# A change to a kernel

A Trainium2 kernel in raw Bass. Each change is traced through the code before it is run; then its result is given, and at the end why.

## The reference

~~~python
import numpy as np
import jax
import jax.numpy as jnp
def _softmax(x, axis=-1):
    return jax.nn.softmax(x, axis=axis)
def _gelu(x):
    return jax.nn.gelu(x, approximate=True)
def _silu(x):
    return jax.nn.silu(x)
def _sigmoid(x):
    return jax.nn.sigmoid(x)
def _layernorm(x, axis=-1, eps=1e-05):
    m = jnp.mean(x, axis=axis, keepdims=True)
    v = jnp.var(x, axis=axis, keepdims=True)
    return (x - m) / jnp.sqrt(v + eps)
def _scatter_add(tgt, idx, src, axis=0):
    return tgt.at[idx].add(src)
def _segment_sum(src, seg, n):
    return jax.ops.segment_sum(src, seg, n)
kernel_name = 'mk_adj_preln_d1_adj_r2_30725a'
def setup_inputs(seed: int=0):
    np.random.seed(seed)
    _w = jnp.asarray
    def _rec_inputs():
        import jax
        import jax.numpy as jnp
        _gk = jax.random.key(seed)
        x = -0.0005207 + 1.001 * jax.random.normal(jax.random.fold_in(_gk, 1), (8192, 128), jnp.float32)
        _a = jax.random.bernoulli(jax.random.fold_in(_gk, 2), 0.00195312, (8192, 8192))
        _a = jnp.logical_or(_a, jnp.swapaxes(_a, -1, -2))
        _a = jnp.logical_or(_a, jnp.eye(8192, dtype=bool))
        _af = _a.astype(jnp.float32)
        _af = _af * jax.random.uniform(jax.random.fold_in(_gk, 3), (8192, 8192), jnp.float32, 0.05, 1)
        adj = _af
        return (x, adj)
    x, adj = _rec_inputs()
    def _L0_gnn_setup():
        import jax, jax.numpy as jnp
        import numpy as np
        ALPHA = 0.1
        N, F = (8192, 128)
        key = jax.random.key(seed)
        k1, k2, k3 = jax.random.split(key, 3)
        x = jax.random.normal(k1, (N, F), dtype=jnp.float32)
        adj = jax.random.uniform(k2, (N, N), dtype=jnp.float32)
        h = jax.random.normal(k3, (N, F), dtype=jnp.float32)
        return {'x': x, 'adj': adj, 'h': h}
    _L0_gnn_all = _L0_gnn_setup()
    _L0_gnn_in = {k: v for k, v in _L0_gnn_all.items() if k in ('h',)}
    del _L0_gnn_all
    return {'x': x, 'adj': adj, 'L0_gnn_h': _L0_gnn_in['h']}
def reference(x, adj, L0_gnn_h):
    import jax
    import jax.numpy as jnp
    def _L0_gnn_ref(x, adj, h):
        import jax, jax.numpy as jnp
        import numpy as np
        ALPHA = 0.1
        N, F = (8192, 128)
        return (1.0 - ALPHA) * (adj @ x) + ALPHA * h
    h = jnp.maximum(_layernorm(x, axis=-1), 0.0)
    x = x + _L0_gnn_ref(h, adj, L0_gnn_h)
    return x
_drawn_inputs = setup_inputs
def setup_inputs(seed=0):
    import zlib
    import numpy as np
    out = dict(_drawn_inputs(seed))
    spreads = {}
    factors = {'L0_gnn_h': 3.787}
    for name, (base, spread) in spreads.items():
        noise = np.random.default_rng([zlib.crc32(name.encode()), seed]).standard_normal(out[name].shape)
        drawn = base * np.exp(spread * noise) if base else spread * noise
        out[name] = jnp.asarray(drawn.astype(out[name].dtype))
    for name, factor in factors.items():
        out[name] = (out[name] * factor).astype(out[name].dtype)
    return out
~~~

## The kernel

This version passes the check below.

~~~python
from contextlib import ExitStack
import concourse.bass as bass
from concourse import mybir
N, F = 8192, 128
P = 128
BLOCKS = N // P
SEG = 512
CHUNKS = N // SEG
QUAD = 4
PIECE = QUAD * SEG
ALPHA = 0.1
EPS = 1e-5
WIDE = 8
QUADS = WIDE // QUAD
WIDE_PIECES = BLOCKS * QUADS
TALL_PIECES = BLOCKS // QUAD
PIECES = WIDE_PIECES + (CHUNKS - WIDE) * TALL_PIECES
NATIVE_BLOCKS = 1
NATIVE = NATIVE_BLOCKS * QUADS
RAW_SLOTS, SPLIT_SLOTS = 6, 3
EARLY, EARLY_LOW = 24, 20
PARTS = {_q: 2 for _q in range(EARLY)}
LOW_PARTS = {_q: 2 for _q in range(EARLY_LOW)}
PART = PIECE // 2
FINE = range(NATIVE, 14)
BY_SCALAR = [(0, 1), (1, 1)]
UNIT = 4
UNITS = BLOCKS // UNIT
X_RING, H_RING = 6, 4
GROUPS = [(0, 1), (1, UNIT)] + [(_b, _b + UNIT) for _b in range(UNIT, BLOCKS, UNIT)]
LOAD_X_AT = {7: 2}
STATS_AT, AGGREGATE_AT, SHIFT_AT = {7: [8, 9], 8: [10, 11]}, {8: 3}, {NATIVE: 2, 10: 3}
SCALE_AT, HIGH_H_AT, LOW_H_AT = {3: (1, 0), 4: (1, 1), 12: (2, 0), 13: (2, 1)}, {5: 1, 14: 2}, {6: 1, 15: 2}
for _u in range(3, UNITS):
    _d = UNIT * QUADS * _u - 11
    LOAD_X_AT[_d] = _u
    for _k in range(UNIT):
        STATS_AT[_d + _k] = [_u * UNIT + _k]
    AGGREGATE_AT[_d + 4] = SHIFT_AT[_d + 5] = _u + 1
    SCALE_AT[_d + 7], SCALE_AT[_d + 8] = (_u, 0), (_u, 1)
    HIGH_H_AT[_d + 9] = LOW_H_AT[_d + 10] = _u
FINISH = [(0, WIDE_PIECES), (1, WIDE_PIECES + 3)]
for _j in range(1, CHUNKS - WIDE):
    FINISH.append((WIDE + _j - 1, WIDE_PIECES + TALL_PIECES * _j + 1))
    if _j + 1 < WIDE:
        FINISH.append((_j + 1, WIDE_PIECES + TALL_PIECES * _j + 8))
FINISH.append((CHUNKS - 1, PIECES))
FINISH_AT = {at: n for n, (_, at) in enumerate(FINISH)}
TURN_OF = {c: n for n, (c, _) in enumerate(FINISH)}
RES_RING = 8
RES_LOAD_AT, RES_SUM_AT = {}, {}
for _n, (_, _at) in enumerate(FINISH):
    RES_LOAD_AT[44 + 10 * _n if _n < RES_RING else _at - 9] = _n
    RES_SUM_AT[45 + 10 * _n if _n < RES_RING else _at - 8] = _n
WARM_UP = 18
def parts(q):
    n = PARTS.get(q, 1)
    width = PIECE // n
    return [(i, slice(i * width, (i + 1) * width)) for i in range(n)]
def ends(q, halves):
    if q in FINE:
        return [2, 3, 4]
    return [2, 4] if q in halves else [4]
def steps(q, halves):
    begin = 0
    for end in ends(q, halves):
        yield begin * PARTS.get(q, 1) // QUAD, slice(begin * SEG, end * SEG)
        begin = end
def steps_through(q, halves, seg=QUAD - 1):
    own = next(i for i, end in enumerate(ends(q, halves)) if seg < end) + 1
    return sum(len(ends(k, halves)) for k in range(NATIVE, q)) + own
def part_of(q, seg):
    return seg * PARTS.get(q, 1) // QUAD
def pieces_of_chunk(c):
    if c < WIDE:
        return WIDE_PIECES - QUADS + c // QUAD + 1
    return WIDE_PIECES + (c - WIDE + 1) * TALL_PIECES
def build(nc, x, adj_early, adj_wide, adj_tall, res, out):
    fp32, fp32r, bf16 = mybir.dt.float32, mybir.dt.float32r, mybir.dt.bfloat16
    ALU = mybir.AluOpType
    ACT = mybir.ActivationFunctionType
    ctx = ExitStack()
    with ctx:
        def sb(name, shape, dt=fp32):
            return ctx.enter_context(nc.sbuf_tensor(name, shape, dt))
        def sem(name):
            return ctx.enter_context(nc.semaphore(name))
        h_hi = sb("h_hi", [P, BLOCKS, F], fp32r)
        h_lo = sb("h_lo", [P, BLOCKS, F], fp32r)
        raw = sb("raw", [P, RAW_SLOTS, PIECE])
        a_hi = sb("a_hi", [P, SPLIT_SLOTS, PIECE], fp32r)
        a_lo = sb("a_lo", [P, SPLIT_SLOTS, PIECE], fp32r)
        x_sb = sb("x_sb", [P, X_RING * UNIT, F])
        h_full = sb("h_full", [P, H_RING * UNIT, F])
        res_sb = sb("res_sb", [P, 2, SEG])
        residual = sb("residual", [P, RES_RING, SEG])
        finished = sb("finished", [P, 2, SEG])
        stats = sb("stats", [P, BLOCKS, 6])
        mean_var = sb("mean_var", [P, BLOCKS, 2])
        var_eps = sb("var_eps", [P, BLOCKS])
        exponent = sb("exponent", [P, UNIT])
        rstd = sb("rstd", [P, BLOCKS])
        shift = sb("shift", [P, BLOCKS])
        warm = sb("warm", [P, SEG // 2], bf16)
        acc = ctx.enter_context(nc.psum_tensor("acc", [P, WIDE, SEG], fp32))
        x_landed = [sem(f"x_landed{n}") for n in range(UNITS + 1)]
        part_landed = [[sem(f"part_landed{s}_{i}") for i in range(2)] for s in range(RAW_SLOTS)]
        raw_landed = [sem(f"raw_landed{s}") for s in range(RAW_SLOTS)]
        res_landed = sem("res_landed")
        stored = [sem(f"stored{s}") for s in range(2)]
        warm_ready = sem("warm_ready")
        exponent_ready = sem("exponent_ready")
        stats_ready = sem("stats_ready")
        mean_var_ready = sem("mean_var_ready")
        var_eps_ready = sem("var_eps_ready")
        rstd_ready = sem("rstd_ready")
        positive_ready = sem("positive_ready")
        scale_ready = sem("scale_ready")
        first_h_ready = sem("first_h_ready")
        h_full_ready = sem("h_full_ready")
        h_hi_ready = sem("h_hi_ready")
        h_lo_ready = sem("h_lo_ready")
        hi_ready = sem("hi_ready")
        lo_ready = sem("lo_ready")
        piece_used = sem("piece_used")
        residual_ready = sem("residual_ready")
        finished_ready = sem("finished_ready")
        def landed_turn(q):
            return sum(1 for k in range(q % RAW_SLOTS, q + 1, RAW_SLOTS) if (k in PARTS) == (q in PARTS))
        def wait_landed(engine, q, i):
            if q in PARTS:
                engine.wait_ge(part_landed[q % RAW_SLOTS][i], 16 * landed_turn(q))
            else:
                engine.wait_ge(raw_landed[q % RAW_SLOTS], 16 * landed_turn(q))
        def load_part(engine, q, i, cols):
            n = PARTS[q]
            at = (i % (n // 2)) * (PIECE // n)
            engine.dma_start(raw[:, q % RAW_SLOTS, cols],
                             adj_early[q, i // (n // 2), :, at:at + PIECE // n]
                             ).then_inc(part_landed[q % RAW_SLOTS][i], 16)
        def in_x(k):
            return k % (X_RING * UNIT)
        def in_h(k):
            return k % (H_RING * UNIT)
        block = ctx.enter_context(nc.Block())
        @block.sync
        def _(sp):
            def load_x(n, a, b):
                if a >= X_RING * UNIT:
                    sp.wait_ge(h_full_ready, a // UNIT - X_RING + 1)
                sp.dma_start(x_sb[:, in_x(a):in_x(a) + b - a, :], x[:, a:b, :]).then_inc(x_landed[n], 16)
            def load_piece(q):
                if q >= RAW_SLOTS + NATIVE:
                    sp.wait_ge(lo_ready, steps_through(q - RAW_SLOTS, LOW_PARTS))
                elif q >= RAW_SLOTS:
                    sp.wait_ge(piece_used, q - RAW_SLOTS + 1)
                if q in PARTS:
                    for i, cols in parts(q):
                        if (q, i) not in BY_SCALAR:
                            load_part(sp, q, i, cols)
                else:
                    source = adj_wide[q - EARLY, :, :] if q < WIDE_PIECES else adj_tall[q - WIDE_PIECES, :, :]
                    sp.dma_start(raw[:, q % RAW_SLOTS, :], source).then_inc(raw_landed[q % RAW_SLOTS], 16)
            def load_residual(n):
                if n:
                    sp.wait_ge(residual_ready, n)
                sp.dma_start(res_sb[:, :, :], res[FINISH[n][0], :, :, :]).then_inc(res_landed, 16)
            def store(n):
                sp.wait_ge(finished_ready, n + 1)
                sp.dma_start(out[FINISH[n][0], :, :], finished[:, n % 2, :]).then_inc(stored[n % 2], 16)
            load_x(0, 0, 1)
            for q in range(PIECES):
                if q in LOAD_X_AT:
                    u = LOAD_X_AT[q]
                    load_x(u + 1, u * UNIT, (u + 1) * UNIT)
                load_piece(q)
                if q in RES_LOAD_AT:
                    load_residual(RES_LOAD_AT[q])
                if q - RAW_SLOTS - 1 in FINISH_AT:
                    store(FINISH_AT[q - RAW_SLOTS - 1])
            last = len(FINISH) - 1
            sp.wait_ge(finished_ready, last + 1)
            sp.dma_start(out[FINISH[last][0], :, 0:SEG // 2],
                         finished[:, last % 2, 0:SEG // 2]).then_inc(stored[last % 2], 16)
            sp.wait_ge(finished_ready, last + 2)
            sp.dma_start(out[FINISH[last][0], :, SEG // 2:SEG],
                         finished[:, last % 2, SEG // 2:SEG]).then_inc(stored[last % 2], 16)
            sp.wait_ge(stored[(last + 1) % 2], 16 * ((last + 1) // 2))
            sp.wait_ge(stored[last % 2], 16 * (last // 2 + 2))
        @block.gpsimd
        def _(pool):
            nc.gpsimd.memset(warm[:, :], 0.0).then_inc(warm_ready, 1)
            nc.gpsimd.memset(exponent[:, :], -0.5).then_inc(exponent_ready, 1)
            pool.wait_ge(exponent_ready, 1)
            for g, (a, b) in enumerate(GROUPS):
                pool.wait_ge(var_eps_ready, g + 1)
                nc.gpsimd.tensor_tensor(rstd[:, a:b], var_eps[:, a:b], exponent[:, 0:b - a],
                                        ALU.pow).then_inc(rstd_ready, 1)
        @block.scalar
        def _(act):
            def scale_h(blocks):
                for k in blocks:
                    last = nc.scalar.activation(h_full[:, in_h(k), :], x_sb[:, in_x(k), :], ACT.Relu,
                                                bias=shift[:, k:k + 1], scale=rstd[:, k:k + 1])
                return last
            def high_h(u):
                act.wait_ge(h_full_ready, u + 1)
                a, at = u * UNIT, in_h(u * UNIT)
                nc.scalar.activation(h_hi[:, a:a + UNIT, :], h_full[:, at:at + UNIT, :],
                                     ACT.Copy).then_inc(h_hi_ready, 1)
            def scale_unit(u, half):
                a = u * UNIT + 2 * half
                if half == 0:
                    g = next(g for g, (first, end) in enumerate(GROUPS) if first <= a < end)
                    act.wait_ge(scale_ready, g)
                    if u >= H_RING:
                        act.wait_ge(h_lo_ready, u - H_RING + 1)
                last = scale_h(range(a, a + 2))
                if half == 1:
                    last.then_inc(h_full_ready, 1)
            act.dma_start(x_sb[:, 1:UNIT, :], x[:, 1:UNIT, :]).then_inc(x_landed[1], 16)
            for q, i in BY_SCALAR:
                load_part(act, q, i, dict(parts(q))[i])
            act.dma_start(x_sb[:, UNIT:2 * UNIT, :], x[:, UNIT:2 * UNIT, :]).then_inc(x_landed[2], 16)
            act.wait_ge(scale_ready, 1)
            scale_h(range(1, UNIT)).then_inc(h_full_ready, 1)
            act.wait_ge(first_h_ready, 1)
            high_h(0)
            for q in range(NATIVE, PIECES):
                for i, cols in steps(q, PARTS):
                    wait_landed(act, q, i)
                    if cols.start == 0 and q >= NATIVE + SPLIT_SLOTS:
                        act.wait_ge(piece_used, q - SPLIT_SLOTS + 1)
                    nc.scalar.activation(a_hi[:, q % SPLIT_SLOTS, cols], raw[:, q % RAW_SLOTS, cols],
                                         ACT.Copy).then_inc(hi_ready, 1)
                if q in SCALE_AT:
                    scale_unit(*SCALE_AT[q])
                if q in HIGH_H_AT:
                    high_h(HIGH_H_AT[q])
        @block.vector
        def _(dve):
            def statistics(k):
                return nc.vector.bn_stats(stats[:, k, :], x_sb[:, in_x(k), :])
            def wait_x(k):
                if k % UNIT == 0 and k:
                    dve.wait_ge(x_landed[k // UNIT + 1], 16)
            def aggregate(g):
                a, b = GROUPS[g]
                dve.wait_ge(stats_ready, g + 1)
                for k in range(a, b):
                    last = nc.vector.bn_aggr(mean_var[:, k, :], stats[:, k, :])
                last.then_inc(mean_var_ready, 1)
                dve.wait_ge(mean_var_ready, g + 1)
                nc.vector.tensor_scalar(var_eps[:, a:b], mean_var[:, a:b, 1], EPS, None,
                                        ALU.add).then_inc(var_eps_ready, 1)
            def make_shift(g):
                a, b = GROUPS[g]
                dve.wait_ge(rstd_ready, g + 1)
                nc.vector.scalar_tensor_tensor(out=shift[:, a:b], in0=mean_var[:, a:b, 0], scalar=-1.0,
                                               in1=rstd[:, a:b], op0=ALU.mult,
                                               op1=ALU.mult).then_inc(scale_ready, 1)
            def low_h(u):
                a, at = u * UNIT, in_h(u * UNIT)
                dve.wait_ge(h_hi_ready, u + 1)
                nc.vector.tensor_tensor(h_lo[:, a:a + UNIT, :], h_full[:, at:at + UNIT, :],
                                        h_hi[:, a:a + UNIT, :].bitcast(fp32), ALU.subtract).then_inc(h_lo_ready, 1)
            def low_a(q):
                for _, cols in steps(q, LOW_PARTS):
                    dve.wait_ge(hi_ready, steps_through(q, PARTS, cols.stop // SEG - 1))
                    if cols.start == 0 and q >= NATIVE + SPLIT_SLOTS:
                        dve.wait_ge(piece_used, q - SPLIT_SLOTS + 1)
                    nc.vector.tensor_tensor(a_lo[:, q % SPLIT_SLOTS, cols], raw[:, q % RAW_SLOTS, cols],
                                            a_hi[:, q % SPLIT_SLOTS, cols].bitcast(fp32),
                                            ALU.subtract).then_inc(lo_ready, 1)
            def add_residual(n):
                dve.wait_ge(res_landed, 16 * (n + 1))
                if n >= RES_RING:
                    dve.wait_ge(finished_ready, n - RES_RING + 1)
                nc.vector.scalar_tensor_tensor(out=residual[:, n % RES_RING, :], in0=res_sb[:, 1, :], scalar=ALPHA,
                                               in1=res_sb[:, 0, :], op0=ALU.mult,
                                               op1=ALU.add).then_inc(residual_ready, 1)
            def finish(n, cols):
                c = FINISH[n][0]
                if cols.start == 0:
                    dve.wait_ge(residual_ready, n + 1)
                    dve.wait_ge(piece_used, pieces_of_chunk(c))
                    if n >= 2:
                        dve.wait_ge(stored[n % 2], 16 * (n // 2))
                nc.vector.scalar_tensor_tensor(out=finished[:, n % 2, cols], in0=acc[:, c % WIDE, cols],
                                               scalar=1.0 - ALPHA, in1=residual[:, n % RES_RING, cols],
                                               op0=ALU.mult, op1=ALU.add).then_inc(finished_ready, 1)
            dve.wait_ge(x_landed[0], 16)
            statistics(0).then_inc(stats_ready, 1)
            aggregate(0)
            nc.vector.tensor_scalar(x_sb[:, 0, :], x_sb[:, 0, :], mean_var[:, 0, 0:1], 0.0, ALU.subtract,
                                    ALU.max).then_inc(positive_ready, 1)
            dve.wait_ge(positive_ready, 1)
            dve.wait_ge(rstd_ready, 1)
            nc.vector.tensor_scalar(h_full[:, 0, :], x_sb[:, 0, :], rstd[:, 0:1], None,
                                    ALU.mult).then_inc(first_h_ready, 1)
            dve.wait_ge(x_landed[1], 16)
            for k in range(1, UNIT):
                last = statistics(k)
            last.then_inc(stats_ready, 1)
            aggregate(1)
            make_shift(1)
            low_h(0)
            for k in range(UNIT, 2 * UNIT):
                wait_x(k)
                last = statistics(k)
            last.then_inc(stats_ready, 1)
            aggregate(2)
            for q in range(NATIVE, PIECES):
                low_a(q)
                for k in STATS_AT.get(q, []):
                    wait_x(k)
                    last = statistics(k)
                    if any(k == end - 1 for _, end in GROUPS):
                        last.then_inc(stats_ready, 1)
                if q in AGGREGATE_AT:
                    aggregate(AGGREGATE_AT[q])
                if q in SHIFT_AT:
                    make_shift(SHIFT_AT[q])
                if q in LOW_H_AT:
                    low_h(LOW_H_AT[q])
                if q in FINISH_AT:
                    finish(FINISH_AT[q], slice(0, SEG))
                if q in RES_SUM_AT:
                    add_residual(RES_SUM_AT[q])
            last = len(FINISH) - 1
            finish(last, slice(0, SEG // 2))
            finish(last, slice(SEG // 2, SEG))
        @block.tensor
        def _(pe):
            pe.wait_ge(warm_ready, 1)
            for _ in range(WARM_UP):
                nc.tensor.matmul(acc[:, WIDE - 1, 0:SEG // 2], warm[:, 0:P], warm[:, :], start=True, stop=True)
            pe.wait_ge(first_h_ready, 1)
            for q in range(NATIVE):
                k, quad = q // QUADS, q % QUADS
                for j in range(QUAD):
                    wait_landed(pe, q, part_of(q, j))
                    last = nc.tensor.matmul(acc[:, quad * QUAD + j, :], h_full[:, k, :],
                                            raw[:, q, j * SEG:(j + 1) * SEG], start=(k == 0), stop=False)
                last.then_inc(piece_used, 1)
            for q in range(NATIVE, WIDE_PIECES):
                k, quad, slot = q // QUADS, q % QUADS, q % SPLIT_SLOTS
                fresh = quad == 0 and (k == NATIVE_BLOCKS or k % UNIT == 0)
                if fresh:
                    pe.wait_ge(h_hi_ready, k // UNIT + 1)
                bounds = [0] + (ends(q, PARTS) if q in PARTS else [2, 4])
                for half in [range(a, b) for a, b in zip(bounds, bounds[1:])]:
                    for j in half:
                        cols = slice(j * SEG, (j + 1) * SEG)
                        pe.wait_ge(hi_ready, steps_through(q, PARTS, j))
                        nc.tensor.matmul(acc[:, quad * QUAD + j, :], h_hi[:, k, :], a_hi[:, slot, cols],
                                         start=False, stop=False)
                    if fresh and half.start == 0:
                        pe.wait_ge(h_lo_ready, k // UNIT + 1)
                    for j in half:
                        cols = slice(j * SEG, (j + 1) * SEG)
                        nc.tensor.matmul(acc[:, quad * QUAD + j, :], h_lo[:, k, :], a_hi[:, slot, cols],
                                         start=False, stop=False)
                for j in range(QUAD):
                    cols = slice(j * SEG, (j + 1) * SEG)
                    pe.wait_ge(lo_ready, steps_through(q, LOW_PARTS, j))
                    last = nc.tensor.matmul(acc[:, quad * QUAD + j, :], h_hi[:, k, :], a_lo[:, slot, cols],
                                            start=False, stop=(k == BLOCKS - 1))
                last.then_inc(piece_used, 1)
            for q in range(WIDE_PIECES, PIECES):
                c, p = WIDE + (q - WIDE_PIECES) // TALL_PIECES, (q - WIDE_PIECES) % TALL_PIECES
                slot, bank = q % SPLIT_SLOTS, acc[:, c % WIDE, :]
                if p == 0:
                    pe.wait_ge(finished_ready, TURN_OF[c % WIDE] + 1)
                pe.wait_ge(hi_ready, steps_through(q, PARTS))
                for b in range(QUAD):
                    k, cols = p * QUAD + b, slice(b * SEG, (b + 1) * SEG)
                    nc.tensor.matmul(bank, h_hi[:, k, :], a_hi[:, slot, cols], start=(k == 0), stop=False)
                    nc.tensor.matmul(bank, h_lo[:, k, :], a_hi[:, slot, cols], start=False, stop=False)
                pe.wait_ge(lo_ready, steps_through(q, LOW_PARTS))
                for b in range(QUAD):
                    k, cols = p * QUAD + b, slice(b * SEG, (b + 1) * SEG)
                    last = nc.tensor.matmul(bank, h_hi[:, k, :], a_lo[:, slot, cols], start=False,
                                            stop=(k == BLOCKS - 1))
                last.then_inc(piece_used, 1)
def kernel(x, adj, L0_gnn_h):
    import numpy as np
    import concourse.bacc as bacc
    from concourse.bass_utils import run_bass_kernel_spmd
    x, adj, h0 = np.asarray(x), np.asarray(adj), np.asarray(L0_gnn_h)
    wide = WIDE * SEG
    adj_wide = np.ascontiguousarray(
        adj[:wide].reshape(QUADS, QUAD, SEG, BLOCKS, P).transpose(3, 0, 4, 1, 2)
    ).reshape(WIDE_PIECES, P, PIECE)
    adj_early = np.ascontiguousarray(adj_wide[:EARLY].reshape(EARLY, P, 2, PART).transpose(0, 2, 1, 3))
    adj_tall = np.ascontiguousarray(
        adj[wide:].reshape(CHUNKS - WIDE, SEG, TALL_PIECES, QUAD, P).transpose(0, 2, 4, 3, 1)
    ).reshape(PIECES - WIDE_PIECES, P, PIECE)
    x_t = x.reshape(CHUNKS, SEG, F).transpose(0, 2, 1)
    h0_t = h0.reshape(CHUNKS, SEG, F).transpose(0, 2, 1)
    arrays = {
        "x_dram": np.ascontiguousarray(x.reshape(BLOCKS, P, F).transpose(1, 0, 2)),
        "early_dram": adj_early,
        "wide_dram": np.ascontiguousarray(adj_wide[EARLY:]),
        "tall_dram": adj_tall,
        "res_dram": np.ascontiguousarray(np.stack([x_t, h0_t], axis=2)),
    }
    nc = bacc.Bacc("TRN2", target_bir_lowering=False, num_devices=1)
    ins = [nc.dram_tensor(name, a.shape, mybir.dt.from_np(a.dtype), kind="ExternalInput").ap()
           for name, a in arrays.items()]
    out = nc.dram_tensor("out_dram", (CHUNKS, F, SEG), mybir.dt.float32, kind="ExternalOutput").ap()
    build(nc, *ins, out)
    result = run_bass_kernel_spmd(nc, [arrays], core_ids=[0]).results[0]["out_dram"]
    return np.ascontiguousarray(result.reshape(CHUNKS, F, SEG).transpose(0, 2, 1)).reshape(N, F)
~~~

## The check

Each version is built for the chip and then run in the instruction-level simulator with its race detector on. The run must end, and the outputs must be finite and agree with the reference within bounds. A version can fail by a data race, a semaphore race, a deadlock, NaN or inf, wrong values, a read of memory that it has not written, or a refusal by the build. The simulator fills memory that was never written with NaN and refuses most reads of bytes that still belong to an earlier tile. The race detector takes semaphore waits and drains, with what follows from them, as order. Queue order serves between TensorE's matmuls and transposes, except in the row-tile case below; on another engine it does not order a compute instruction's write after an earlier compute instruction's read, whatever the distance. It also counts as data races, when nothing orders them, two engines on one PSUM bank and 32-partition quadrant, reads included; two matmuls from different row tiles of one tiling mode into one bank and quadrant; and two Pool instructions in which different Q7 cores both read or both write the same 16 partitions, the cores being counted from each operand's start partition. A wait on an engine's compute instruction covers its earlier compute instructions. Most reads of SBUF or PSUM bytes last written under another tensor's name are refused, padding included.

## Change 1, to the kernel above

~~~diff
--- before.py
+++ after.py
@@ -361,11 +361,13 @@
                         cols = slice(j * SEG, (j + 1) * SEG)
                         nc.tensor.matmul(acc[:, quad * QUAD + j, :], h_lo[:, k, :], a_hi[:, slot, cols],
                                          start=False, stop=False)
+                pe.wait_ge(lo_ready, steps_through(q, LOW_PARTS))
                 for j in range(QUAD):
-                    cols = slice(j * SEG, (j + 1) * SEG)
-                    pe.wait_ge(lo_ready, steps_through(q, LOW_PARTS, j))
-                    last = nc.tensor.matmul(acc[:, quad * QUAD + j, :], h_hi[:, k, :], a_lo[:, slot, cols],
-                                            start=False, stop=(k == BLOCKS - 1))
+                    for top, i in ((0, j), (P // 2, (j + 1) % QUAD)):
+                        cols = slice(i * SEG, (i + 1) * SEG)
+                        rows = slice(top, top + P // 2)
+                        last = nc.tensor.matmul(acc[:, quad * QUAD + i, :], h_hi[rows, k, :], a_lo[rows, slot, cols],
+                                                start=False, stop=(k == BLOCKS - 1), tile_position=(top, 0))
                 last.then_inc(piece_used, 1)
             for q in range(WIDE_PIECES, PIECES):
                 c, p = WIDE + (q - WIDE_PIECES) // TALL_PIECES, (q - WIDE_PIECES) % TALL_PIECES
~~~

### Trace

1. The single hunk is in the PE loop over `range(NATIVE, WIDE_PIECES)`.
 - The per-bank `pe.wait_ge(lo_ready, steps_through(q, LOW_PARTS, j))` becomes one wait for the whole piece, before the loop.
 - Each K=128 matmul `h_hi` by `a_lo` becomes two K=64 matmuls, rows 0:64 at tile (0, 0) and rows 64:128 at tile (64, 0). The lower one targets bank `(j + 1) % QUAD` of the quad.
 - `cols`, `rows`, `stop` and `last` follow `i`. `piece_used` is still incremented once.

2. Hoisted wait, values. NATIVE = 2, FINE = 2..13, LOW_PARTS = 0..19. At q=2, `steps_through(2, LOW_PARTS)` is 0 + 3 = 3, and `low_a(2)` makes three increments. At q=14 it is 36 + 2 = 38. At q=127 it is 36 + 12 + 108 = 156, the count DVE reaches after that piece. Every value matches the end of `low_a(q)`.

3. Can the later wait deadlock? `low_a(q)` waits for `hi_ready` of the same piece and `piece_used` at q-2. At q=5 that is 3, given by pieces 0, 1 and 2. ScalarE's `a_hi` wait is the same. Neither needs the current piece's `piece_used`, so PE waits only on work that can proceed. `finish` for the wide chunks comes later and asks for completed pieces. This closes.

4. Operands. `h_hi[rows, k, :]` is 64 partitions by 128 fp32r. `a_lo[rows, slot, cols]` is 64 by 512. Both start at partition 0 or 64, matching the row of `tile_position`. The output is `[128, 512]` fp32, one 2 KiB bank from partition 0, matching column 0. TensorE start rows 0 and 64 are allowed positions. `h_hi` and `a_lo` were written over all 128 partitions before `h_hi_ready` and `lo_ready`, so no half is unwritten.

5. Arithmetic. For each j, the upper half adds to bank j and the lower half to bank j+1 mod 4. Over four trips each bank gets rows 0:64 once and rows 64:128 once, from the same k and the same 512 columns. For bank 3 these are (top 0, j=3) and (top 64, j=2). For bank 0 they are j=0 and j=3. The sums are complete if the adds land one by one. `start=False` clears none of the written bits. `stop` at k=63 appears on both halves, and the Trainium skill's PSUM page says `last_mm` has no observable effect.

6. Does rotating the banks keep different row tiles out of one bank? At q=2, quad 0, the issue order is:
 - j=0: T0 to bank 0, T64 to bank 1
 - j=1: T0 to bank 1, T64 to bank 2
 - j=2: T0 to bank 2, T64 to bank 3
 - j=3: T0 to bank 3, T64 to bank 0
 
 The two members of each pair use different banks. Across pairs, T64 to bank 1 is directly followed by T0 to bank 1. The same happens at banks 2 and 3, and bank 0 meets both tiles at the first and last issue.

7. Is there an order between those writes? No wait stands inside the j loop; the only one is on `lo_ready` before it. The only increment is on `last`, to `piece_used`, and PE never waits on that semaphore. The check says queue order between TensorE instructions does not serve across row tiles. The Trainium skill's PSUM page states that two TensorE writes from different row tiles of one tiling mode into one bank and quadrant raise a collision, and software must synchronise them. Both matmuls here have a 64-row tile shape, hence one mode, and each output covers all four quadrants. The pair T64/T0 on bank 1 is therefore unordered and conflicting.

8. A middle and the last trip. At q=65, quad 1, T64 to bank 5 precedes T0 to bank 5. At q=127, T64 to bank 5 again precedes T0 to bank 5, with the same lack of waits.

9. Reuse of slots. `piece_used` sits on the final T64 matmul. The Trainium skill's TensorE page says matmuls complete in program order, so it covers the earlier reads of `a_lo[:, slot]`. `finish` waits on the same semaphore for the banks. No separate failure is found there.

10. Weighing. Sums, counts, operand starts and progress hold. The certain fault is the cross-row-tile conflict, first met in piece 2 at bank 1 and present on every schedule, with no wait that could remove it. A build refusal of the 64-row fp32r tile is only a slight possibility. The forecast is a data race on a PSUM bank.

Verdict before the run: it fails with a data race (chance of passing: 5 in 100).

### Result

The version failed with a data race.

~~~text
PsumBankConflict: PSUM bank conflict (core 0): PE WRITE(acc) and the earlier PE WRITE(acc) both use PSUM bank 1, partitions 0-31, and nothing orders them: the earlier instruction is PE instruction #36 and engine PE is only synchronized with PE instructions through #0. PSUM collision: two Tensor Engine matmuls from different row tiles (stationary operands at SBUF partitions 64 and 0, tiling mode 64x128) write the same PSUM bank quadrant (partitions 0-127 and 0-127) without ordering. The PE array runs different row tiles of one tiling mode concurrently; on trn2 this is NRT error 1004 (PSUM_COLLISION) at 4 or more fp32 columns per matmul and silently wrong sums at 1-2 columns.
Prior Instruction I-2910 :  PE Matmult out=[dt.float32@acc_set+512:[[4096, 128], [1, 512]]] in=[dt.float32r@a_lo_set+397824:[[6144, 64], [1, 512]], dt.float32r@h_hi_set+524416:[[8192, 64], [1, 128]]] start_tensor_calc=False stop_tensor_calc=False tile_size=(64, 128) tile_position=(64, 0) 
Current Instruction I-2911 :  PE Matmult out=[dt.float32@acc_set+512:[[4096, 128], [1, 512]]] in=[dt.float32r@a_lo_set+4608:[[6144, 64], [1, 512]], dt.float32r@h_hi_set+128:[[8192, 64], [1, 128]]] start_tensor_calc=False stop_tensor_calc=False tile_size=(64, 128) tile_position=(0, 0) 
~~~

## Trying a fix

Steps 6 and 7 found this fault: I-2910 is piece 2's T64 write at j=0 and I-2911 the T0 write at j=1, both on bank 1. PE's synchronisation through #0 does not cover #36. A repair that keeps both 64-row tiles in each bank must order each bank's two row-tile writes.

~~~diff
--- before.py
+++ after.py
@@ -124,4 +124,5 @@
         lo_ready = sem("lo_ready")
         piece_used = sem("piece_used")
+        tiles_done = sem("tiles_done")
         residual_ready = sem("residual_ready")
         finished_ready = sem("finished_ready")
@@ -364,5 +365,8 @@
                 pe.wait_ge(lo_ready, steps_through(q, LOW_PARTS))
                 for j in range(QUAD):
-                    for top, i in ((0, j), (P // 2, (j + 1) % QUAD)):
+                    if j == QUAD // 2:
+                        last.then_inc(tiles_done, 1)
+                        pe.wait_ge(tiles_done, q - NATIVE + 1)
+                    for top, i in ((0, j), (P // 2, (j + QUAD // 2) % QUAD)):
                         cols = slice(i * SEG, (i + 1) * SEG)
                         rows = slice(top, top + P // 2)
~~~

Trips 0 and 1 write banks 0, 2, 1, 3 once each; trips 2 and 3 write 2, 0, 3, 1. The wait between orders every opposite-tile pair, and the next piece's wait covers this piece before its quad returns. The count rises once per piece to 126, already issued before each wait, so it cannot deadlock. A semaphore is added. Remaining risks are the 64-row to full-array transitions and stop on both halves; both look slight. Chance of passing: 88 in 100.

The patched version stopped with an error in the simulator.

~~~text
RuntimeError: I-5672: start=False matmul into acc outside an open accumulation group in that PSUM bank (none started, already stopped, or the data belongs to another group): missing start=True?
~~~

### A second try, on top of the first

The run shows no bank conflict now: the first fault is gone, and another that it hid shows. The message names I-5672, a `start=False` matmul into acc with no open accumulation group. Every bank of `acc` was opened by the `k == 0` matmuls, so "already stopped" is the case that fits. The change's `stop=(k == BLOCKS - 1)` sits on both row halves. At k=63, in pieces 126 and 127, trips 0 and 1 write each of the quad's four banks once with stop set. Trips 2 and 3 then write each again with `start=False`, after its group was closed. I-5672 is likely the first of these. Stop must stand only on each bank's final write. With the rotation by `QUAD // 2`, that is exactly the trips with `j >= QUAD // 2`. The tall loop's stop is already on its last matmul.

~~~diff
--- before.py
+++ after.py
@@ -372,5 +372,6 @@
                         rows = slice(top, top + P // 2)
                         last = nc.tensor.matmul(acc[:, quad * QUAD + i, :], h_hi[rows, k, :], a_lo[rows, slot, cols],
-                                                start=False, stop=(k == BLOCKS - 1), tile_position=(top, 0))
+                                                start=False, stop=(k == BLOCKS - 1 and j >= QUAD // 2),
+                                                tile_position=(top, 0))
                 last.then_inc(piece_used, 1)
             for q in range(WIDE_PIECES, PIECES):
~~~

At k=63 each bank's first half-write now leaves its group open and the second closes it: trip 2 closes banks 2 and 0 of the quad, trip 3 closes 3 and 1. `finish` reads only after `piece_used` covers both. No count, wait or operand changes. What remains is a fault later than this message, in the tall pieces or final stores, whose code the change never touched; that risk is small. Chance of passing: 95 in 100.

The patched version passed the check.

The pass confirms both repairs together: one `tiles_done` wait per piece orders each bank's two row-tile writes, and stop stands on the later one. It cures the fault and keeps the 64-row split and the hoisted wait. It gives up the rotation by one bank and overlap of trip 1 with trip 2. The tall loop has no row tiles to mend. The patched version was not run on a chip.

## Why change 1 failed

The rule that decides the first fault is in the message and in the Trainium skill's PSUM page: TensorE writes from different row tiles of one tiling mode may not meet unordered in one bank and quadrant. Before the change, full 128-row matmuls protected these lines.

The second fault has a rule of its own, which the simulator enforces: a `start=False` matmul issued as these are needs an open accumulation group in its bank, so here stop belongs only on the group's last write.

A chip would be harmed by the first fault: that page reports error 1004 at 4 or more fp32 columns, and these matmuls have 512. It gives `last_mm` no observable effect, so the second is a refusal by the simulator. The changed version was not run on a chip either.

The trace in hindsight. The forecast was right for the fault that stopped the changed version: steps 6 and 7 hold. Recounted, 3, 38 and 156 for `lo_ready` in step 2, `piece_used` 3 at q=5, and bank 5 at q=65 and q=127 all hold. One sentence of step 1 is false: of `cols`, `rows`, `stop` and `last`, only `cols` follows `i`; `rows` follows `top`, `stop` follows `k`, and `last` is simply the latest matmul issued. Step 5 saw stop on both halves and weighed it only by what a chip does, so the trace missed the second fault, which the first fix ran into. In step 10, no wait was present, but one can remove the conflict, as the patched version shows. The changed version's run already settled step 10's doubt about a build refusal. That run did not reach the later pieces; the patched version's pass bears out the completed sums and the progress there, with its own rotation and wait.

To carry over. When a matmul is split by contraction rows into row tiles that add into shared PSUM banks, write out the bank of each matmul in issue order and look for an ordering wait or an explicit drain between any two row tiles of one tiling mode that meet in a bank and quadrant, across neighbouring pairs as well as within one. Then check that stop stands only on the last write of each accumulation group in its bank.
